# A change to a kernel

A Trainium2 kernel in raw Bass. Each change is traced through the code before it is run; then its result is given, and at the end why.

## The inputs

The reference program's inputs, by name, type and shape:

~~~text
x: float32 [32, 128, 512]
cond_1024: float32 [32, 512]
itok_BxS_2_50255: int32 [32, 128]
L0_cond_router_w: float32 [8, 512]
L0_cond_router_t_w: float32 [8, 512]
L0_cond_router_bias: float32 [8]
L0_cond_sw1: float32 [1024, 512]
L0_cond_sw3: float32 [1024, 512]
L0_cond_sw2: float32 [512, 1024]
L0_cond_rw1: float32 [8, 256, 512]
L0_cond_rw2: float32 [8, 512, 256]
L0_ffn_Wp1: float32 [512, 128]
L0_ffn_bp1: float32 [128]
L0_ffn_Wp2: float32 [128, 8]
L0_ffn_bp2: float32 [8]
L0_ffn_W1: float32 [8, 512, 1024]
L0_ffn_b1: float32 [8, 1024]
L0_ffn_W2: float32 [8, 1024, 512]
L0_ffn_b2: float32 [8, 512]
L0_ffn_Wo: float32 [512, 512]
L0_ffn_bo: float32 [512]
L1_cond_time_maa_k: float32 [512]
L1_cond_time_maa_r: float32 [512]
L1_cond_w_recept: float32 [512, 512]
L1_cond_w_key: float32 [16, 512, 1024]
L1_cond_w_value: float32 [16, 1024, 512]
L1_ffn_wf: float32 [512, 512]
L1_ffn_uf: float32 [512, 512]
L1_ffn_bf: float32 [512]
L1_ffn_wi: float32 [512, 512]
L1_ffn_ui: float32 [512, 512]
L1_ffn_bi: float32 [512]
L1_ffn_wc: float32 [512, 512]
L1_ffn_uc: float32 [512, 512]
L1_ffn_bc: float32 [512]
L1_ffn_wo: float32 [512, 512]
L1_ffn_uo: float32 [512, 512]
L1_ffn_bo: float32 [512]
L1_ffn_in_c: float32 [512]
~~~

## The kernel

This version passes the check below. Parts that the changes do not touch are left out, as marked.

~~~python
import concourse.bass as bass
from concourse import mybir
from contextlib import ExitStack
FP32 = mybir.dt.float32
FP32R = mybir.dt.float32r
BF16 = mybir.dt.bfloat16
I32 = mybir.dt.int32
U32 = mybir.dt.uint32
ALU = mybir.AluOpType
ACT = mybir.ActivationFunctionType
AX = mybir.AxisListType.X
P = 128
NB = 32
NTOK = NB * P
D = 512
DC = D // P
HS = 1024
HC = HS // P
HR = 256
RC = HR // P
ER = 8
EH = 16
CAP = NTOK // EH
RT = 2 * NTOK // P + ER
NSLOT = RT * P
SLOT1, SLOT2, SLOTH, GATE1, GATE2, TOKEN = range(6)
REC = 6
EARLY = 5
ROUTED_BYTES = ER * 4 * HS * 4
AHEAD_BYTES = 4 * D * 4
UNITS = 6
STATE_BYTES = (2 * D + 2 * UNITS * HS + 2 * D + D) * 4
# ... lines 33 to 38 stand in the diff
    eng.wait_ge(sem, n)
def wait_apart(eng, sem, n):
    if isinstance(n, int) and n <= 0:
        return
    eng.wait_ge(sem, n)
    eng.nop(nofuse=True)
def software_pipeline(eng, tiles, stages, unroll=1):
# ... lines 46 to 72 left out
def sems(nc, ctx, prefix, names):
    own = {n[1:]: nc.alloc_semaphore(prefix + n[1:]) for n in names.split() if n[0] == "~"}
    names = " ".join(n for n in names.split() if n[0] != "~")
    made = {n: ctx.enter_context(nc.semaphore(prefix + n)) for n in names.split()}
    def clear():
        numbers = sorted(sem.num for sem in made.values())
        while numbers:
            run = 1
            while run < len(numbers) and numbers[run] == numbers[0] + run:
                run += 1
            nc.sync.sem_clear(range(numbers[0], numbers[0] + run))
            numbers = numbers[run:]
    ctx.callback(clear)
    return made | own
def stage_shared(nc, ins, d, keep):
    G = 8
    TG = NB // G
    NU = 12
# ... lines 91 to 96 stand in the diff
    keep["x"] = nc.alloc_sbuf_tensor_at("s2_x", [P, 4, D], FP32, offset=at - AHEAD_BYTES)
    with ExitStack() as ctx:
        right = lambda n, s, t=FP32: ctx.enter_context(nc.sbuf_tensor("s1_" + n, s, t, side="right"))
        sb = lambda n, s, t=FP32: ctx.enter_context(nc.sbuf_tensor("s1_" + n, s, t))
        ps = lambda n, s, t=FP32: ctx.enter_context(nc.psum_tensor("s1_" + n, s, t))
        S = sems(nc, ctx, "s1_", "const hash_const late_const ~x_in0 ~x_in1 logits_t logits_sum logits bias_ps bias "
# ... lines 103 to 125 left out
        before = sb("before", [P, P], BF16)
# ... lines 127 to 143 left out
        score, sel, oh2 = (scratch[:, n].rearrange("p (e i) -> p e i", e=ER) for n in range(3))
        oh1 = sb("oh1", [P, EH, NB])
        member = sb("member", [P, EH, NB], BF16)
        col = sb("col", [P, 8, NB])
# ... lines 148 to 153 stand in the diff
        in_tile = oh1[:].rearrange("p e i -> p (e i)").bitcast(BF16).rearrange("p (a n) -> p a n", a=NPAIR)
        tile_of = scratch[:].rearrange("p a n -> p (a n)").bitcast(BF16)[:, 0:NPAIR * 2 * RT].rearrange("p (a v t) -> p a v t", a=NPAIR, v=2)
        tile_ge = scratch[:].rearrange("p a n -> p (a n)")[:, 0:RT * ER].rearrange("p (t e) -> p t e", e=ER)
        zero = sb("zero", [P, D])
        place = sb("place", [P, 2, 2, NB])
        lane = sb("lane", [P, 1])
        token_list = sb("token_list", [P, 2, RT])
# ... lines 161 to 163 left out
        ht_hi = sb("ht_hi", [P, HC, TG, P], FP32R)
        ht_lo = sb("ht_lo", [P, HC, TG, P], FP32R)
        o_sb = sb("o_sb", [P, 2, D])
# ... lines 167 to 174 left out
        first_ps = ps("first", [P, D])
# ... lines 176 to 192 left out
        block = ctx.enter_context(nc.Block(no_gpsimd_drain=True))
        @block.sync
        def _(sp):
            sp.dma_start(x_raw, ins["xt_groups"][0]).then_inc(S["xt_in"], 16)
            for half, layer in COLUMNS:
# ... lines 198 to 200 left out
                sp.dma_start(columns[half][layer],
                             ins["sw"][units, :, half * D:(half + 1) * D].rearrange("u p n -> p u n")
                             ).then_inc(S[f"half_in{half}{layer}"], 16)
# ... lines 204 to 256 left out
        def _(act):
# ... lines 258 to 268 left out
            def load_x(g):
# ... lines 270 to 314 left out
            def o_out(g):
# ... lines 316 to 338 left out
        def _(dve):
            done = [0]
            def op(ins_):
                done[0] += 1
                ins_.then_inc(S["dve"], 1)
                dve.wait_ge(S["dve"], done[0])
# ... lines 345 to 393 left out
            def hash_slots():
# ... lines 395 to 397 left out
                pos, keep_, slot = col[:, 2], col[:, 3], col[:, 4]
# ... lines 399 to 434 left out
            tiles_f, end, base, lasts, jump = (cnt_f[:, n] for n in range(5))
# ... lines 436 to 446 left out
            def slots():
                first_tile = no8[:, :, 0]
                slot = t1[:, 0:ER]
# ... lines 450 to 469 left out
                for c, one in ((0, oh1[:, 0:ER]), (1, oh2)):
                    op(dve.tensor_tensor(t2[:, 0:ER], slot, one, ALU.mult))
                    op(dve.tensor_reduce(col[:, c], t2[:, 0:ER].rearrange("p e i -> p i e"), AX, ALU.add))
                    (op, lambda x: signal(x, "rec_done"))[c](dve.tensor_copy(rec[:, :, SLOT1 + c], col[:, c]))
            def places():
                for c in range(2):
                    op(dve.tensor_scalar(hid, rec[:, :, SLOT1 + c], 7, None, ALU.arith_shift_right))
                    op(dve.tensor_copy(place[:, c, 0], hid))
                    op(dve.tensor_scalar(hid, rec[:, :, SLOT1 + c], P - 1, None, ALU.bitwise_and))
                    op(dve.tensor_copy(place[:, c, 1], hid))
# ... lines 480 to 485 stand in the diff
                n = i % TG
                if n == 0:
                    wait_for(dve, S["list_ps"], i // TG)
                for c in range(2):
# ... lines 490 to 493 left out
                    dve.tensor_scalar(tile_of[:, 2 * n + c, 1], tile_no[:, :, 0], tile, float(i), ALU.is_equal,
# ... lines 495 to 502 left out
            def hidden(g, c):
                banks = NG if g else NG0
                if c < HC:
                    dve.wait_ge(S["silu"], g * HC + c + 1)
                    wait_for(dve, S["h_lo"], g * HC + c - 1)
# ... lines 508 to 510 left out
                if c > 0:
                    dve.wait_ge(S["h_hi"], g * HC + c)
                    dve.tensor_tensor(ht_lo[:, c - 1], h[:, (c - 1) % 2], ht_hi[:, c - 1],
                                      ALU.subtract).then_inc(S["h_lo"], 1)
# ... lines 515 to 593 left out
        def _(pe):
# ... lines 595 to 635 left out
            def rank():
# ... lines 637 to 641 left out
            def down(g, lists=0):
                first = isinstance(g, int) and g == 0
# ... lines 644 to 646 left out
                for m in range(TG):
# ... lines 648 to 653 left out
                    wait_for(pe, S["o_ready"], g * TG + m - 1)
                    for k in range(HC):
                        if m == 0:
                            pe.wait_ge(S["h_lo"], g * HC + k + 1)
                        mm = product(pe, o_ps[m % 2][:], (ht_hi[:, k, m], ht_lo[:, k, m]), (sw2_hi[:, k], sw2_lo[:, k]),
                                     k == 0, k == HC - 1)
                    mm.then_inc(S["mm2"], 1)
# ... lines 661 to 701 left out
            list_tokens(G - 1, G - 1)
            down(G - 1, G)
def stage_routed(nc, ins, d, keep):
    with ExitStack() as ctx:
# ... lines 706 to 728 stand in the diff
        LATE_AT = 2
        flat = lambda w, n: w[:, n].rearrange("p k n -> p (k n)")
        last_rows = wo_raw[0:NB].rearrange("b (a n) -> b a n", n=D)
        routed, y, shared = [last_rows[:, 0], last_rows[:, 1]], last_rows[:, 2], last_rows[:, 3]
        pairs = wo_raw[0:1, 0:NB * NB].rearrange("o (i j) -> o i j", j=NB)
        rec = sb("rec", [NB, REC], I32)
        rec_f = rec[:].bitcast(FP32)
# ... lines 736 to 758 left out
        logit_ps = th_bank[0][0:NB, 1, 0, 0:ER]
        key_ps = th_bank[0][0:1, 1, 0, 0:NB]
        block = ctx.enter_context(nc.Block(no_gpsimd_drain=True))
        @block.sync
# ... lines 763 to 768 stand in the diff
                             (batch_no[:], ins["c_batch"])):
                sp.dma_start(dst, src).then_inc(S["params_in"], 16)
            def store(i):
                sp.wait_ge(S["o_ready"], i + 1)
                sp.dma_start(d["routed"][i * P:(i + 1) * P], o_sb[:, i % NI]).then_inc(S[f"o_out{i % NI}"], 16)
            def load(i):
                if i == WO_AT[0] + 1:
                    sp.wait_ge(S["wo_lo"], 1)
                    sp.dma_start(wo_raw[:], ins["square"][1]).then_inc(S["wo_in1"], 16)
                if i == WO_AT[1] + 1:
# ... lines 779 to 794 stand in the diff
                pool.wait_ge(S["tx"], i - NI + 1)
                pool.indirect_dma_start(x[:, i % NI], None, ins["x_rows"],
                                        bass.IndirectOffsetOnAxis(idx[:, i:i + 1].bitcast(U32), 0)
                                        ).then_inc(E[f"tile_in{i % NI}"], 16)
                if i == ER + 2 * NI + 2:
                    pool.wait_ge(S["rec_in"], 16)
                    pool.wait_ge(S["wo_lo"], 2)
                    for n in range(NI):
                        pool.wait_ge(S[f"o_out{n}"], 16 * ER // NI)
# ... lines 804 to 808 left out
        def _(act):
# ... lines 810 to 813 left out
            def gelu(i):
                act.wait_ge(S["mm1"], i + 1)
                wait_for(act, S["th"], i - 1)
                act.activation(h[:, i % 2], h_ps[i % 2][:], ACT.Gelu).then_inc(S["gelu"], 1)
            def h_hi(i):
                act.wait_ge(S["th"], i + 1)
                wait_for(act, S["mm2"], i - 1)
                act.activation(ht_hi[:, i % 2], th_ps[i % 2], ACT.Copy).then_inc(S["h_hi"], 1)
            def o_copy(i):
                act.wait_ge(S["mm2"], i + 1)
                wait_for(act, S[f"o_out{i % NI}"], i // NI * 16)
                act.activation(o_sb[:, i % NI], o_ps[i % 2][:], ACT.Copy).then_inc(S["o_ready"], 1)
            def late_hi(i):
                n = i - LATE_AT
                if 0 <= n < len(LATE):
                    e, layer = LATE[n]
                    act.wait_ge(S[f"w_in{e}"], 16)
                    act.activation(w[:, e, layer, 0], w_raw[e][:, layer, 1], ACT.Copy).then_inc(S["w_hi"], 1)
            def wo_hi(i):
                if i in WO_AT:
                    m = WO_AT.index(i)
                    act.wait_ge(S[f"wo_in{m}"], 16)
                    act.activation(flat(keep["wo_hi"], m), wo_raw[:], ACT.Copy).then_inc(S["wo_hi"], 1)
# ... lines 837 to 845 left out
        def _(dve):
            done = [0]
            def op(ins_):
                done[0] += 1
                ins_.then_inc(S["dve"], 1)
                dve.wait_ge(S["dve"], done[0])
# ... lines 852 to 854 left out
            def x_lo_(i):
                dve.wait_ge(S["x_hi"], i + 1)
                dve.tensor_tensor(x_lo[:, i % 2], tx_ps[i % 2][:], x_hi[:, i % 2], ALU.subtract).then_inc(S["x_lo"], 1)
            def h_lo(i):
                dve.wait_ge(S["h_hi"], i + 1)
                dve.tensor_tensor(ht_lo[:, i % 2], th_ps[i % 2], ht_hi[:, i % 2], ALU.subtract).then_inc(S["h_lo"], 1)
            def late_lo(i):
                n = i - LATE_AT
                if 0 <= n < len(LATE):
                    e, layer = LATE[n]
                    dve.wait_ge(S["w_hi"], n + 1)
                    dve.tensor_tensor(w[:, e, layer, 1], w_raw[e][:, layer, 1], w[:, e, layer, 0],
                                      ALU.subtract).then_inc(S["w_lo"], 1)
            def wo_lo(i):
                if i in WO_AT:
                    m = WO_AT.index(i)
                    dve.wait_ge(S["wo_hi"], m + 1)
                    dve.tensor_tensor(flat(keep["wo_lo"], m), wo_raw[:], flat(keep["wo_hi"], m),
                                      ALU.subtract).then_inc(S["wo_lo"], 1)
            new, rank, halves = turn_f[:, 0], turn_f[:, 1], turn_f[:, 2:4]
            run_no, later, is_last = run_f[:, 0], run_f[:, 1], run_f[:, 2]
            def combine():
                dve.wait_ge(S["params_in"], 16 * 6)
                dve.wait_ge(S["shared_in"], 16)
# ... lines 879 to 905 left out
            def set_order():
                op(dve.tensor_scalar(order[:, 0], key_i[:], 5, None, ALU.arith_shift_right))
                op(dve.tensor_scalar(order[:, 1], key_i[:], NB - 1, None, ALU.bitwise_and))
                op(dve.memset(new, 1.0))
                op(dve.tensor_tensor(new[:, 1:NB], order[:, 0, 1:NB], order[:, 0, 0:NB - 1], ALU.not_equal))
                op(dve.tensor_copy(order[:, 2], new))
            def set_halves():
                op(dve.memset(halves, 1.0))
                op(dve.tensor_tensor_scan(rank, halves[:, 0], new, 0.0, ALU.mult, ALU.add))
                for layer in range(2):
                    op(dve.tensor_scalar(halves[:, layer], rank, 2.0, float(layer), ALU.mult, ALU.add))
                op(dve.tensor_scalar(thirds[:], halves, 11.0, None, ALU.mult))
                op(dve.tensor_scalar(thirds[:], thirds[:], 5, None, ALU.arith_shift_right))
                op(dve.scalar_tensor_tensor(table[0:1, 0:2], thirds[:], -float(NW), halves, ALU.mult, ALU.add))
                op(dve.tensor_scalar(is_last, table[0:1, 1], float(NW - 1), -float(NW), ALU.is_equal, ALU.mult))
                op(dve.tensor_scalar(is_last, is_last, 1.0, None, ALU.add))
                op(dve.tensor_tensor(table[0:1, 3], is_last, table[0:1, 1], ALU.add))
            def pair_runs():
                op(dve.tensor_scalar(run_no, order[:, 0], 1.0, None, ALU.add))
# ... lines 925 to 930 left out
                signal(dve.tensor_tensor(table[0:1, 2], later, order[:, 2], ALU.mult), "ordered")
# ... lines 932 to 957 left out
        def _(pe):
# ... lines 959 to 966 left out
            def turn_x(i):
                pe.wait_ge(E[f"tile_in{i % NI}"], i // NI * 16 + 16)
# ... lines 969 to 972 left out
            def up(i):
# ... lines 974 to 976 left out
                wait_for(pe, S["gelu"], i - 1)
# ... lines 978 to 982 left out
            def turn_h(i):
                pe.wait_ge(S["gelu"], i + 1)
                wait_for(pe, S["h_lo"], i - 1)
# ... lines 986 to 989 left out
                mm.then_inc(S["th"], 1)
            def down(i):
                pe.wait_ge(S["h_lo"], i + 1)
                if EARLY <= i < ER:
                    pe.wait_ge(S["w_lo"], 2 * (i - EARLY) + 2)
                wait_for(pe, S["o_ready"], i - 1)
# ... lines 996 to 999 left out
                mm.then_inc(S["mm2"], 1)
# ... lines 1001 to 1019 left out
            straight(RT, [(2, find_weights), (2, up), (1, turn_x), (3, down), (2, keep_weights), (2, turn_h), (0, choose)])
def stage_choose(nc, ins, d, keep):
    return
def stage_ffn(nc, ins, d, keep):
# ... lines 1024 to 1075 stand in the diff
        h_ps = [ps(f"h_ps{n}", [P, D]) for n in range(2)]
        th_ps = [ps(f"th_ps{n}", [P, DC, P]) for n in range(2)]
        ty_ps = ps("ty_ps", [P, DC, P])
        tz_ps = ps("tz_ps", [P, DC, P])
        z_ps = ps("z_ps", [P, D])
        square_ps = ps("square_ps", [P, D])
        r_ps = th_ps[0][:].rearrange("p k n -> p (k n)")
        block = ctx.enter_context(nc.Block(no_gpsimd_drain=True))
        def batch(eng, i):
            return eng.value_load(order[0:1, 1, bass.ds(i, 1)], min_val=0, max_val=NB - 1)
        def expert(eng, i):
            return eng.value_load(order[0:1, 0, bass.ds(i, 1)], min_val=0, max_val=ER - 1)
        def is_new(eng, i):
            return eng.value_load(order[0:1, 2, bass.ds(i, 1)], min_val=0, max_val=1) > 0
        def slot(eng, layer, i):
            return eng.value_load(table[0:1, layer, bass.ds(i, 1)], min_val=0, max_val=NW - 1)
# ... lines 1092 to 1112 stand in the diff
                sp.dma_start(b1[:], ins["b1"][e].partition_broadcast(P), cond=new).then_inc(S["b1_in"], 16)
            def load_b2(i, n, turn):
                e, new = expert(sp, i), is_new(sp, i)
                wait_apart(sp, S["z_add"], i)
                sp.dma_start(b2[:], ins["b2"][e].partition_broadcast(P), cond=new).then_inc(S["b2_in"], 16)
            def store_x1(i, n, turn):
                b = batch(sp, i)
                wait_apart(sp, S["x1"], i + 1)
                wait_apart(sp, S["dx"], i)
                for p0, p1 in ((0, 112), (112, P - 1)):
                    sp.dma_start(prev[p0 + 1:p1 + 1], x1[p0:p1]).then_inc(S["prev_in"], 16)
                sp.dma_start(prev[0:1], ins["cond"][bass.ds(b, 1)]).then_inc(S["prev_in"], 16)
                sp.dma_start(d["x1"][b], x1[:]).then_inc(S["x1_out"], 16)
                wait_apart(sp, S["xk_sent"], (i - 1) * 16)
                sp.dma_start(hrec[:, n], d["rec"][b]).then_inc(S[f"hrec_in{n}"], 16)
            def store_r(i, n, turn):
                b = batch(sp, i)
                sp.wait_ge(S["r_ready"], i + 1)
                sp.dma_start(d["r"][b], r[:]).then_inc(S["r_out"], 16)
            def load_hashed(i, n, turn):
                if isinstance(i, int) and i == NB - 1:
# ... lines 1134 to 1144 stand in the diff
                    pool.indirect_dma_start(routed[k][:], None, d["routed"],
                                            bass.IndirectOffsetOnAxis(rec[:, n, slot:slot + 1].bitcast(U32), 0)
                                            ).then_inc(S[f"routed{k + 1}_in"], 16)
            def add_base(i, n, turn):
                pool.wait_ge(S["x_in"], i * 16 + 16)
                pool.wait_ge(S["y"], i + 1)
                wait_for(pool, S["base"], i)
# ... lines 1152 to 1154 left out
                pool.tensor_tensor(base[:, n], base_part[:], bo[:], ALU.add).then_inc(S["base"], 1)
            def mix(i, n, turn):
                if not (isinstance(i, int) and i == NB - 1):
                    pool.wait_ge(S["prev_in"], i * 48 + 48)
                    pool.tensor_tensor(dx[:], prev[:], x1[:], ALU.subtract).then_inc(S["dx"], 1)
                    pool.wait_ge(S["dx"], i + 1)
                    pool.tensor_tensor(k_part[:], dx[:], maa_r[:], ALU.mult).then_inc(S["r_part"], 1)
                    pool.wait_ge(S["r_part"], i + 1)
                    wait_for(pool, S["txr"], i)
                    pool.tensor_tensor(xr[:], k_part[:], x1[:], ALU.add).then_inc(S["xr"], 1)
                    pool.wait_ge(S["xr"], i + 1)
                    pool.tensor_tensor(k_part[:], dx[:], maa_k[:], ALU.mult).then_inc(S["k_part"], 1)
                    pool.wait_ge(S["k_part"], i + 1)
                    wait_for(pool, S["xk_sent"], i * 16)
                    pool.tensor_tensor(xk[:], k_part[:], x1[:], ALU.add).then_inc(S["xk"], 1)
                pool.wait_ge(S[f"hrec_in{n}"], turn * 16 + 16)
                wait_apart(pool, S["xk"], i + 1)
                pool.indirect_dma_start(d["hash_in"], bass.IndirectOffsetOnAxis(hrec[:, n, SLOTH:SLOTH + 1].bitcast(U32), 0),
                                        xk[:], None, bounds_check=NTOK - 1, oob_is_err=False).then_inc(S["xk_sent"], 16)
            def scale_bo(i, n, turn):
                if isinstance(i, int) and i == 0:
                    pool.wait_ge(S["params_in"], 48)
                    pool.tensor_scalar(bo[:], bo[:], 0.3, None, ALU.mult).then_inc(S["bo_scaled"], 1)
                    pool.wait_ge(S["bo_scaled"], 1)
            software_pipeline(pool, NB, [(0, gather), (0, scale_bo), (1, add_base), (3, mix)], 2)
        @block.scalar
# ... lines 1181 to 1201 stand in the diff
                                  cond=new).then_inc(S[f"w2_in{k}{n}"], 16)
            def gelu(m):
                def stage(i, n, turn):
                    act.wait_ge(S["h_add"], 2 * i + m + 1)
                    wait_for(act, S["th"], 2 * i + m - 1)
                    act.activation(h[:, m], h_pre[:, m], ACT.Gelu).then_inc(S["gelu"], 1)
                return stage
            def h_hi(m):
                def stage(i, n, turn):
                    act.wait_ge(S["th"], 2 * i + m + 1)
                    wait_for(act, S["mm2"], i)
                    act.activation(ht_hi[:, m * DC:(m + 1) * DC], th_ps[m][:], ACT.Copy).then_inc(S["h_hi"], 1)
                return stage
            def part_hi(dst, src, turned, used, per, name):
                def stage(i, n, turn):
                    act.wait_ge(S[turned], i + 1)
                    wait_for(act, S[used], per * i)
                    act.activation(dst[:], src[:], ACT.Copy).then_inc(S[name], 1)
# ... lines 1220 to 1234 left out
        def _(dve):
            def h_add(m):
                def stage(i, n, turn):
                    dve.wait_ge(S["h_ps"], 2 * i + m + 1)
                    if m == 0:
                        dve.wait_ge(S["b1_in"], i * 16 + 16)
                    wait_for(dve, S["gelu"], 2 * i + m - 1)
# ... lines 1242 to 1244 left out
            def h_lo(m):
                def stage(i, n, turn):
                    dve.wait_ge(S["h_hi"], 2 * i + m + 1)
                    dve.tensor_tensor(ht_lo[:, m * DC:(m + 1) * DC], th_ps[m][:], ht_hi[:, m * DC:(m + 1) * DC],
                                      ALU.subtract).then_inc(S["h_lo"], 1)
                return stage
            def part_lo(dst, src, hi, hi_done, name):
                def stage(i, n, turn):
                    dve.wait_ge(S[hi_done], i + 1)
                    dve.tensor_tensor(dst[:], src[:], hi[:], ALU.subtract).then_inc(S[name], 1)
# ... lines 1255 to 1260 left out
            def x1_(i, n, turn):
                dve.wait_ge(S["mmo"], i + 1)
                dve.wait_ge(S["base"], i + 1)
                wait_for(dve, S["xk"], i)
                wait_for(dve, S["x1_out"], i * 16)
                dve.scalar_tensor_tensor(x1[:], square_ps[:], 0.3, base[:, n], ALU.mult, ALU.add).then_inc(S["x1"], 1)
            def combine(i, n, turn):
                dve.wait_ge(S[f"rec_in{n}"], turn * 16 + 16)
                dve.wait_ge(S["shared_in"], i * 16 + 16)
                dve.wait_ge(S["routed1_in"], i * 16 + 16)
# ... lines 1271 to 1273 left out
                dve.wait_ge(S["routed2_in"], i * 16 + 16)
# ... lines 1275 to 1278 left out
            def last_mix(i, n, turn):
                if isinstance(i, int) and i == NB - 1:
                    dve.wait_ge(S["prev_in"], NB * 48)
                    dve.wait_ge(S["xk"], NB - 1)
                    dve.tensor_tensor(dx[:], prev[:], x1[:], ALU.subtract).then_inc(S["dx"], 1)
                    dve.wait_ge(S["dx"], NB)
                    dve.tensor_tensor(k_part[:], dx[:], maa_r[:], ALU.mult).then_inc(S["r_part"], 1)
                    dve.wait_ge(S["r_part"], NB)
                    dve.wait_ge(S["txr"], NB - 1)
                    dve.tensor_tensor(xr[:], k_part[:], x1[:], ALU.add).then_inc(S["xr"], 1)
                    dve.wait_ge(S["xr"], NB)
                    dve.tensor_tensor(k_part[:], dx[:], maa_k[:], ALU.mult).then_inc(S["k_part"], 1)
                    dve.wait_ge(S["k_part"], NB)
                    dve.wait_ge(S["xk_sent"], (NB - 1) * 16)
                    dve.tensor_tensor(xk[:], k_part[:], x1[:], ALU.add).then_inc(S["xk"], 1)
# ... lines 1294 to 1304 left out
        def _(pe):
            now = {}
            def weights(layer, part, k, c):
                return half[:, bass.ds(now[layer], 1), k, part, c * D:(c + 1) * D].rearrange("p o n -> p (o n)")
            def find_weights(i, n, turn):
                now["up"], now["down"] = slot(pe, 0, i), slot(pe, 1, i)
            def up(m):
                def stage(i, n, turn):
                    if m == 0:
                        pe.wait_ge(S["y_lo"], i + 1)
# ... lines 1315 to 1321 stand in the diff
                return stage
            def turn_h(m):
                def stage(i, n, turn):
                    pe.wait_ge(S["gelu"], 2 * i + m + 1)
                    wait_for(pe, S["h_lo"], 2 * i + m - 1)
                    if m == 0:
                        wait_for(pe, S["r_ready"], min(i - 3, NB) if isinstance(i, int) else i - 3)
                    for k in range(DC):
                        mm = pe.transpose(th_ps[m][:, k], h[:, m, k * P:(k + 1) * P], ident[:])
                    mm.then_inc(S["th"], 1)
                return stage
            def turn(src, ready, dst, free, free_lag, name):
                def stage(i, n, turn):
                    pe.wait_ge(S[ready], i + 1)
                    wait_for(pe, S[free], min(i - free_lag, NB) if isinstance(i, int) else i - free_lag)
                    for k in range(DC):
                        mm = pe.transpose(dst[:, k], src[:, k * P:(k + 1) * P], ident[:])
                    mm.then_inc(S[name], 1)
                return stage
            def down(i, n, turn):
                wait_for(pe, S["z_add"], i)
# ... lines 1343 to 1349 stand in the diff
                mm.then_inc(S["mm2"], 1)
            def square(out, m, parts, name):
                for k in range(DC):
                    mm = product(pe, out, (parts[0][:, k], parts[1][:, k]), (wo_hi[:, m, k], wo_lo[:, m, k]),
                                 k == 0, k == DC - 1)
                mm.then_inc(S[name], 1)
            def times_wo(i, n, turn):
                pe.wait_ge(S["z_lo"], i + 1)
                wait_for(pe, S["x1"], i)
                square(square_ps[:], 0, (z_hi, z_lo), "mmo")
            def receptance(i, n, turn):
                pe.wait_ge(S["xr_lo"], i + 1)
                pe.wait_ge(S["h_lo"], 2 * (min(i + 3, NB - 1) if isinstance(i, int) else i + 3) + 1)
# ... lines 1363 to 1367 left out
def stage_hashed(nc, ins, d, keep):
    with ExitStack() as ctx:
        sb = lambda n, s, t=FP32: ctx.enter_context(nc.sbuf_tensor("s5_" + n, s, t))
        ps = lambda n, s, t=FP32: ctx.enter_context(nc.psum_tensor("s5_" + n, s, t))
        S = sems(nc, ctx, "s5_", "x_in0 x_in1 w1_in w2_in w1_hi w1_lo w2_hi w2_lo tx0 tx1 x_hi0 x_hi1 x_lo0 x_lo1 "
# ... lines 1373 to 1377 left out
        at = nc.sbuf_top
# ... lines 1379 to 1384 left out
        u, first_c, first_r, first_rec = keep["u"], keep["c"], keep["r"], keep["rec"]
        right = lambda n, s, t=FP32: ctx.enter_context(nc.sbuf_tensor("s5_" + n, s, t, side="right"))
# ... lines 1387 to 1398 left out
        o_sb = [o_0, o_1]
# ... lines 1400 to 1405 left out
        ht_hi = sb("ht_hi", [P, HC, CAP], FP32R)
        ht_lo = sb("ht_lo", [P, HC, CAP], FP32R)
# ... lines 1408 to 1416 left out
        def _(sp):
            def load_x(m):
# ... lines 1419 to 1460 left out
        def _(act):
# ... lines 1462 to 1486 left out
            def h_hi(q):
# ... lines 1488 to 1524 left out
        def _(dve):
# ... lines 1526 to 1543 left out
            def h_lo(q):
# ... lines 1545 to 1619 left out
def stage_recurrent(nc, ins, d, keep, out):
    with ExitStack() as ctx:
        sb = lambda n, s, t=FP32: ctx.enter_context(nc.sbuf_tensor("s6_" + n, s, t))
        ps = lambda n, s, t=FP32: ctx.enter_context(nc.psum_tensor("s6_" + n, s, t))
        S = sems(nc, ctx, "s6_", "params_in wo_in wo_hi wo_lo rec_in ~y_in r_in r_sig x2 tx x_raw x_hi x_lo xpart "
                 "gates added acted ig fc c tc c_hi c_lo uo_in ct_ready const_ps const "
                 "p_hi p_lo p_ps p_add p_tanh x1_in0 x1_in1 x1_in2 x1_in3 p_out out0 out1 out2 out3")
        H = keep["hashed"]
        ctx.enter_context(nc.sbuf_tensor("s6_loaded_ahead", [P, STATE_BYTES // 4], FP32, side="right"))
# ... lines 1629 to 1639 left out
        bo = sb("bo", [P, D])
# ... lines 1641 to 1644 left out
        rec, r = keep["rec"], keep["r"]
# ... lines 1646 to 1892 left out
def lay_out(x, cond_1024, itok_BxS_2_50255, L0_cond_router_w, L0_cond_router_t_w, L0_cond_router_bias, L0_cond_sw1,
# ... lines 1894 to 1916 left out
    a.update(wp1=chunked(L0_ffn_Wp1), wp2=L0_ffn_Wp2, bp1=L0_ffn_bp1[:, None], bp2=L0_ffn_bp2,
             w1=by_expert(L0_ffn_W1), w2=by_expert(L0_ffn_W2), b1=L0_ffn_b1, b2=L0_ffn_b2,
             square=np.stack([square(L0_ffn_Wo), square(L1_cond_w_recept.T)]), bo=L0_ffn_bo, maa_k=L1_cond_time_maa_k,
             maa_r=L1_cond_time_maa_r, cond=cond_1024)
    gate_x = np.concatenate([square(w.T) for w in (L1_ffn_wc, L1_ffn_wi, L1_ffn_wf)], 1)
    gate_w = [L1_ffn_uc, L1_ffn_ui, L1_ffn_uf, L1_ffn_wo]
    a.update(w1h=by_expert(L1_cond_w_key), w2h=by_expert(L1_cond_w_value),
             gate_x=gate_x.reshape(P, EH, -1).swapaxes(0, 1),
             gate_w=np.stack([square(w.T).reshape(P, 2, HS) for w in gate_w]).swapaxes(1, 2).reshape(-1, P, HS),
             gate_bias=np.stack([L1_ffn_bc, L1_ffn_bi, L1_ffn_bf]), uo=chunked(L1_ffn_uo.T).reshape(P, -1),
             bo_r=L1_ffn_bo, in_c=L1_ffn_in_c)
    a.update(constants())
    return a
def build(nc, ins, out):
    with ExitStack() as ctx:
# ... lines 1932 to 1936 left out
        keep = {"ident": ctx.enter_context(nc.sbuf_tensor("ident", [P, P], FP32)),
                "route": ctx.enter_context(nc.sbuf_tensor("route", [P, 2, RT], I32)),
                "order": ctx.enter_context(nc.sbuf_tensor("order", [1, 3, NB], I32))}
# ... lines 1940 to 1958 left out
    ins = {n: nc.dram_tensor("in_" + n, shape, dtype, kind="ExternalInput").ap() for n, (shape, dtype) in SHAPES.items()}
# ... lines 1960 to 1962 left out
~~~

## The check

Each version is built for the chip and then run in the instruction-level simulator with its race detector on. The run must end, and the outputs must be finite and agree with the reference within bounds. A version can fail by a data race, a semaphore race, a deadlock, NaN or inf, wrong values, a read of memory that it has not written, or a refusal by the build. The simulator fills memory that was never written with NaN and refuses most reads of bytes that still belong to an earlier tile.

## Change 1, to the kernel above

~~~diff
--- before.py
+++ after.py
@@ -33,6 +33,10 @@
 EPS = 1e-9
 DVE_BIG = 3.0e38
 NW = 3
+CHECKED = (40, 48, 56, 64, RT)
+CHOICE_BYTES = DC * D * 4
+FIRST_BYTES = (D + 16) * 4
+HALF_BYTES = NW * DC * 2 * HS * 4
 def wait_for(eng, sem, n):
     if isinstance(n, int) and n <= 0:
         return
@@ -91,6 +95,16 @@
     d["w"] = nc.dram_tensor("mid_w", [2 * ER + 2, P, DC, 2, HS], FP32, kind="Internal").ap()
     raw_experts = ins["rw"].rearrange("e p (l n) -> p e l n", l=2)
     keep["table"] = nc.alloc_sbuf_tensor("table", [1, 4, NB], I32, side="right")
+    keep["rec"] = nc.alloc_sbuf_tensor("first_rec", [P, REC], I32, side="right")
+    keep["unused_by"] = nc.alloc_sbuf_tensor("unused_by", [1, 2, len(CHECKED)], I32, side="right")
+    at = nc.sbuf_top - HALF_BYTES
+    keep["half"] = nc.alloc_sbuf_tensor_at("s4_half", [P, NW, DC, 2, HS], FP32R, offset=at)
+    at = nc.sbuf_top - ROUTED_BYTES - AHEAD_BYTES - CHOICE_BYTES
+    for n, name in enumerate(("shared", "bo", "maa_k", "maa_r")):
+        keep["s4_" + name] = nc.alloc_sbuf_tensor_at("s4_" + name, [P, D], FP32, offset=at + n * D * 4)
+    at -= FIRST_BYTES
+    keep["s4_x"] = nc.alloc_sbuf_tensor_at("s4_x", [P, D], FP32, offset=at)
+    keep["s4_rec"] = nc.alloc_sbuf_tensor_at("s4_rec", [P, 2, REC], I32, offset=at + D * 4)
     at = nc.sbuf_top - ROUTED_BYTES
     keep["w"] = nc.alloc_sbuf_tensor_at("s2_w", [P, ER, 2, 2, HS], FP32R, offset=at)
     keep["w_raw"] = [nc.alloc_sbuf_tensor_at(f"s2_raw{e}", [P, 2, 2, HS], FP32, offset=at + e * 4 * HS * 4) for e in range(ER)]
@@ -148,6 +162,7 @@
         cnt_i = sb("cnt_i", [P, ER], I32)
         cnt_f = sb("cnt_f", [P, 6, ER])
         tile_e = sb("tile_e", [P, RT])
+        reached = sb("reached", [1, 2, len(CHECKED)])
         rec = sb("rec", [P, NB, REC], I32)
         rec_f = rec[:].bitcast(FP32)
         NPAIR = 2 * TG
@@ -480,6 +495,13 @@
                 op(dve.tensor_tensor(tile_ge, tile_no[:], end[:, None, :].to_broadcast([P, RT, ER]), ALU.is_ge))
                 op(dve.tensor_reduce(tile_e[:], tile_ge, AX, ALU.add))
                 op(dve.tensor_scalar(keep["route"][0:1, 1], tile_e[0:1], float(ER - 1), None, ALU.min))
+                for n, last_expert in enumerate((3, 5)):
+                    for k, tiles in enumerate(CHECKED):
+                        op(dve.tensor_scalar(reached[:, n, k:k + 1], end[0:1, last_expert:last_expert + 1], float(tiles),
+                                             None, ALU.is_le))
+                op(dve.tensor_copy(keep["unused_by"][:, :, 0:1], reached[:, :, 0:1]))
+                op(dve.tensor_tensor(keep["unused_by"][:, :, 1:], reached[:, :, 1:], reached[:, :, 0:len(CHECKED) - 1],
+                                     ALU.subtract))
                 op(dve.tensor_copy(lane[:], token_no[:, 0:1]))
                 op(dve.tensor_tensor_scan(iota[:], ones[:], ones[:], -1.0, ALU.mult, ALU.add))
             def one_hots(i):
@@ -706,23 +728,28 @@
         sb = lambda n, s, t=FP32: ctx.enter_context(nc.sbuf_tensor("s2_" + n, s, t))
         ps = lambda n, s, t=FP32: ctx.enter_context(nc.psum_tensor("s2_" + n, s, t))
         S = sems(nc, ctx, "s2_", "w_in5 w_in6 w_in7 w_hi w_lo wo_in0 wo_in1 wo_hi wo_lo tx x_hi x_lo mm1 "
-                 "gelu th h_hi h_lo mm2 o_ready o_out0 o_out1 o_out2 o_out3 "
+                 "gelu th h_hi h_lo mm2 o_ready ~o_out0 ~o_out1 ~o_out2 ~o_out3 "
+                 "~s4_rec_in0 ~s4_shared_in ~s4_x_in ~s4_params_in ~s4_w1_in0 ~s4_w1_in1 ~s4_w2_in00 ~s4_w2_in10 "
                  "y_ready rec_in shared_in params_in ~rows_in dve turned turned_read nav nav_gelu logits shifted prob_e "
                  "key key_turned key_read logits_read ordered")
         E = keep["early"]
+        keep["routed"] = S
+        half = keep["half"]
         idx, slots = keep["route"][:, 0], keep["route"][0:1, 1]
         order, table = keep["order"], keep["table"]
         ident = keep["ident"]
         w, w_raw, x = keep["w"], keep["w_raw"], keep["x"]
         ctx.enter_context(nc.sbuf_tensor("s2_loaded_ahead", [P, (ROUTED_BYTES + AHEAD_BYTES) // 4], FP32, side="right"))
+        right = lambda n, s, t=FP32: ctx.enter_context(nc.sbuf_tensor("s2_" + n, s, t, side="right"))
         NI = 4
         x_hi = sb("x_hi", [P, 2, DC, P], FP32R)
         x_lo = sb("x_lo", [P, 2, DC, P], FP32R)
         h = sb("h", [P, 2, HR])
         ht_hi = sb("ht_hi", [P, 2, RC, P], FP32R)
         ht_lo = sb("ht_lo", [P, 2, RC, P], FP32R)
-        o_sb = sb("o_sb", [P, NI, D])
-        wo_raw = sb("wo_raw", [P, DC * D])
+        wo_raw = right("wo_raw", [P, DC * D])
+        right("s4_first", [P, FIRST_BYTES // 4])
+        o_sb = right("o_sb", [P, NI, D])
         WO_AT = (5, 9)
         raw_experts = ins["rw"].rearrange("e p (l n) -> p e l n", l=2)
         LATE = [(e, layer) for e in range(EARLY, ER) for layer in range(2)]
@@ -763,6 +790,8 @@
         def _(sp):
             for e in range(EARLY, ER):
                 sp.dma_start(w_raw[e][:, :, 1], raw_experts[:, e]).then_inc(S[f"w_in{e}"], 16)
+            for n in range(2):
+                sp.wait_ge(E[f"o_out{n}"], 16 * NB // 2)
             sp.dma_start(wo_raw[:], ins["square"][0]).then_inc(S["wo_in0"], 16)
             for dst, src in ((wp1[:], ins["wp1"]), (wp2[:], ins["wp2"]), (bp1[:], ins["bp1"]),
                              (bp2[:], ins["bp2"].partition_broadcast(NB)), (number[:], ins["c_eight"]),
@@ -779,16 +808,32 @@
                     sp.wait_ge(S["wo_lo"], 2)
                     sp.wait_ge(E["rec_out"], 16)
                     sp.dma_start(rec[:], d["rec"][:, P - 1, :]).then_inc(S["rec_in"], 16)
-                    for n in range(2):
-                        sp.wait_ge(E[f"o_out{n}"], 16 * NB // 2)
                     sp.dma_start(shared, d["shared"][:, P - 1, :]).then_inc(S["shared_in"], 16)
+                if i == CHECKED[0] - 4:
+                    sp.wait_ge(S["ordered"], 1)
+                    for dst, src in (("bo", "bo"), ("maa_k", "maa_k"), ("maa_r", "maa_r")):
+                        sp.dma_start(keep["s4_" + dst][:], ins[src].partition_broadcast(P)).then_inc(S["s4_params_in"], 16)
+                    b = sp.value_load(order[0:1, 1, 0:1], min_val=0, max_val=NB - 1)
+                    sp.dma_start(keep["s4_x"][:], ins["x_rows"].rearrange("(b p) n -> b p n", p=P)[b]).then_inc(S["s4_x_in"], 16)
+                    sp.dma_start(keep["s4_shared"][:], d["shared"][b]).then_inc(S["s4_shared_in"], 16)
+                    sp.dma_start(keep["s4_rec"][:, 0], d["rec"][b]).then_inc(S["s4_rec_in0"], 16)
+                if i + 1 in CHECKED:
+                    for layer in range(2):
+                        load_first(layer, CHECKED.index(i + 1))
                 if i == RT // 2:
                     for n in range(2):
                         sp.wait_ge(E[f"part_out{n}"], 16 * ER * 4)
                     sp.wait_ge(E["zero_out"], 16 * (NB + 1))
+            def load_first(layer, n):
+                unused = sp.value_load(keep["unused_by"][0:1, layer, n:n + 1], min_val=0, max_val=1) > 0
+                e = sp.value_load(order[0:1, 0, 0:1], min_val=0, max_val=ER - 1)
+                s = sp.value_load(table[0:1, layer, 0:1], min_val=0, max_val=NW - 1)
+                sp.wait_ge(S["mm2"], CHECKED[n])
+                for k, name in enumerate((("s4_w1_in0", "s4_w1_in1"), ("s4_w2_in00", "s4_w2_in10"))[layer]):
+                    sp.dma_start(half[:, bass.ds(s, 1), 2 * k:2 * k + 2].bitcast(FP32),
+                                 d["w"][bass.ds(2 * e + 2 + layer, 1), :, 2 * k:2 * k + 2].rearrange("o p k s n -> p o k s n"),
+                                 cond=unused).then_inc(S[name], 16)
             straight(RT, [(0, store), (0, load)])
-            for n in range(NI):
-                sp.wait_ge(S[f"o_out{n}"], 16 * RT // NI)
         @block.gpsimd
         def _(pool):
             for i in range(NI, RT):
@@ -1024,52 +1069,51 @@
     with ExitStack() as ctx:
         sb = lambda n, s, t=FP32: ctx.enter_context(nc.sbuf_tensor("s4_" + n, s, t))
         ps = lambda n, s, t=FP32: ctx.enter_context(nc.psum_tensor("s4_" + n, s, t))
-        S = sems(nc, ctx, "s4_", "params_in rec_in0 rec_in1 hrec_in0 hrec_in1 shared_in x_in ~routed1_in ~routed2_in b1_in b2_in "
-                 "w1_in0 w1_in1 w2_in00 w2_in01 w2_in10 w2_in11 "
+        S = sems(nc, ctx, "s4_", "rec_in1 hrec_in0 hrec_in1 ~routed1_in ~routed2_in b1_in b2_in "
+                 "w2_in01 w2_in11 "
                  "part_y y base x_plus_y bo_scaled ty y_hi y_lo h_ps h_add gelu th h_hi "
                  "h_lo mm2 z_add tz z_hi z_lo mmo x1 x1_out prev_in dx k_part xk r_part xr ~xk_sent txr xr_hi "
                  "xr_lo mmr r_ready ~r_out hashed_in hashed_hi")
+        R = keep["routed"]
+        S = S | {n: R["s4_" + n] for n in ("rec_in0", "shared_in", "x_in", "params_in", "w1_in0", "w1_in1", "w2_in00", "w2_in10")}
         keep["ffn"] = S
         ident = keep["ident"]
-        keep["rec"] = nc.alloc_sbuf_tensor("first_rec", [P, REC], I32, side="right")
         at = nc.sbuf_top - 2 * D * 4
         ahead = lambda n, k, t=FP32R: nc.alloc_sbuf_tensor_at("s5_" + n, [P, DC, HS], t, offset=at - k * DC * HS * 4)
         keep["w1_lo"], keep["w1_hi"], keep["w1_raw"] = ahead("w1_lo", 1), ahead("w1_hi", 2), ahead("w1_raw", 3, FP32)
         right = lambda n, s, t=FP32: ctx.enter_context(nc.sbuf_tensor("s4_" + n, s, t, side="right"))
-        half = right("half", [P, NW, DC, 2, HS], FP32R)
+        right("half", [P, HALF_BYTES // 4])
+        half = keep["half"]
         r = right("r", [P, D])
+        y_hi = right("y_hi", [P, DC, P], FP32R)
+        y_lo = right("y_lo", [P, DC, P], FP32R)
+        h_pre = right("h_pre", [P, 2, D])
+        h = right("h", [P, 2, D])
+        ht_hi = right("ht_hi", [P, HC, P], FP32R)
+        ht_lo = right("ht_lo", [P, HC, P], FP32R)
+        z = right("z", [P, D])
+        z_hi = right("z_hi", [P, DC, P], FP32R)
+        z_lo = right("z_lo", [P, DC, P], FP32R)
+        b1 = right("b1", [P, HS])
+        b2 = right("b2", [P, D])
+        base = right("base", [P, 2, D])
+        y_part = right("y_part", [P, D])
+        right("first", [P, (CHOICE_BYTES + FIRST_BYTES) // 4])
+        shared, bo, maa_k, maa_r = (keep["s4_" + n] for n in ("shared", "bo", "maa_k", "maa_r"))
+        x, rec = keep["s4_x"], keep["s4_rec"]
+        prev = right("prev", [P, D])
+        dx = right("dx", [P, D])
+        k_part = right("k_part", [P, D])
+        xk = right("xk", [P, D])
         order = keep["order"]
         table = keep["table"]
-        rec = sb("rec", [P, 2, REC], I32)
         rec_f = rec[:].bitcast(FP32)
         hrec = sb("hrec", [P, 2, REC], I32)
-        shared = sb("shared", [P, D])
-        x = sb("x", [P, D])
         routed = [sb(f"routed{n}", [P, D]) for n in range(2)]
-        y_part = sb("y_part", [P, D])
         y = sb("y", [P, D])
         base_part = sb("base_part", [P, D])
-        base = sb("base", [P, 2, D])
-        b1 = sb("b1", [P, HS])
-        b2 = sb("b2", [P, D])
-        bo = sb("bo", [P, D])
-        maa_k = sb("maa_k", [P, D])
-        maa_r = sb("maa_r", [P, D])
         wo_hi, wo_lo = keep["wo_hi"], keep["wo_lo"]
-        y_hi = sb("y_hi", [P, DC, P], FP32R)
-        y_lo = sb("y_lo", [P, DC, P], FP32R)
-        h_pre = sb("h_pre", [P, 2, D])
-        h = sb("h", [P, 2, D])
-        ht_hi = sb("ht_hi", [P, HC, P], FP32R)
-        ht_lo = sb("ht_lo", [P, HC, P], FP32R)
-        z = sb("z", [P, D])
-        z_hi = sb("z_hi", [P, DC, P], FP32R)
-        z_lo = sb("z_lo", [P, DC, P], FP32R)
         x1 = sb("x1", [P, D])
-        prev = sb("prev", [P, D])
-        dx = sb("dx", [P, D])
-        k_part = sb("k_part", [P, D])
-        xk = sb("xk", [P, D])
         xr = sb("xr", [P, D])
         xr_hi = sb("xr_hi", [P, DC, P], FP32R)
         xr_lo = sb("xr_lo", [P, DC, P], FP32R)
@@ -1092,21 +1136,23 @@
         @block.sync
         def _(sp):
             def load_rec(i, n, turn):
+                if isinstance(i, int) and i == 0:
+                    return
                 b = batch(sp, i)
                 wait_for(sp, S["y"], i - 1)
                 sp.dma_start(rec[:, n], d["rec"][b]).then_inc(S[f"rec_in{n}"], 16)
             def load_shared(i, n, turn):
+                if isinstance(i, int) and i == 0:
+                    return
                 b = batch(sp, i)
                 wait_for(sp, S["part_y"], i)
                 sp.dma_start(shared[:], d["shared"][b]).then_inc(S["shared_in"], 16)
             def load_x(i, n, turn):
+                if isinstance(i, int) and i == 0:
+                    return
                 b = batch(sp, i)
                 wait_apart(sp, S["x_plus_y"], i)
                 sp.dma_start(x[:], ins["x_rows"].rearrange("(b p) n -> b p n", p=P)[b]).then_inc(S["x_in"], 16)
-            def load_params(i, n, turn):
-                if isinstance(i, int) and i == 0:
-                    for dst, src in ((bo, "bo"), (maa_k, "maa_k"), (maa_r, "maa_r")):
-                        sp.dma_start(dst[:], ins[src].partition_broadcast(P)).then_inc(S["params_in"], 16)
             def load_b1(i, n, turn):
                 e, new = expert(sp, i), is_new(sp, i)
                 wait_apart(sp, S["h_add"], 2 * i)
@@ -1134,11 +1180,14 @@
                     sp.wait_ge(S["mm2"], NB)
                     sp.dma_start(keep["w1_raw"][:], ins["w1h"][0]).then_inc(S["hashed_in"], 16)
             software_pipeline(sp, NB, [(0, load_rec), (2, load_b2), (1, load_b1), (3, store_x1), (2, load_hashed),
-                                       (0, load_shared), (0, load_x), (0, load_params), (5, store_r)], 2)
+                                       (0, load_shared), (0, load_x), (5, store_r)], 2)
             sp.wait_ge(S["x1_out"], 16 * NB)
         @block.gpsimd
         def _(pool):
             def gather(i, n, turn):
+                if isinstance(i, int) and i == 0:
+                    for m in range(4):
+                        pool.wait_ge(R[f"o_out{m}"], 16 * RT // 4)
                 pool.wait_ge(S[f"rec_in{n}"], turn * 16 + 16)
                 for k, slot in enumerate((SLOT1, SLOT2)):
                     wait_apart(pool, S[("part_y", "y")[k]], i)
@@ -1181,21 +1230,19 @@
         def _(act):
             def load_w1(i, n, turn):
                 if isinstance(i, int) and i == 0:
-                    e, s = expert(act, 0) + 1, slot(act, 0, 0)
-                    cond = None
-                else:
-                    e = act.value_load(table[0:1, 2, bass.ds(i - 1, 1)], min_val=0, max_val=ER)
-                    s = act.value_load(table[0:1, 3, bass.ds(i - 1, 1)], min_val=0, max_val=NW - 1)
-                    cond = e > 0
+                    return
+                e = act.value_load(table[0:1, 2, bass.ds(i - 1, 1)], min_val=0, max_val=ER)
+                s = act.value_load(table[0:1, 3, bass.ds(i - 1, 1)], min_val=0, max_val=NW - 1)
+                cond = e > 0
                 wait_for(act, S["mm2"], i - 1)
                 wait_apart(act, S["h_ps"], 2 * i - 1)
                 for k in range(2):
                     act.dma_start(half[:, bass.ds(s, 1), 2 * k:2 * k + 2].bitcast(FP32), d["w"][bass.ds(2 * e, 1), :, 2 * k:2 * k + 2].rearrange("o p k s n -> p o k s n"),
                                   cond=cond).then_inc(S[f"w1_in{k}"], 16)
             def load_w2(i, n, turn):
+                if isinstance(i, int) and i == 0:
+                    return
                 e, new, s = expert(act, i), is_new(act, i), slot(act, 1, i)
-                if isinstance(i, int) and i == 0:
-                    act.wait_ge(S["y"], 1)
                 wait_apart(act, S["h_ps"], 2 * i)
                 for k in range(2):
                     act.dma_start(half[:, bass.ds(s, 1), 2 * k:2 * k + 2].bitcast(FP32), d["w"][bass.ds(2 * e + 3, 1), :, 2 * k:2 * k + 2].rearrange("o p k s n -> p o k s n"),
@@ -1315,7 +1362,7 @@
                     wait_for(pe, S["h_add"], 2 * i + m - 1)
                     for k in range(DC):
                         if m == 0 and k % 2 == 0:
-                            pe.wait_ge(S[f"w1_in{k // 2}"], i * 16 + 16)
+                            pe.wait_ge(S[f"w1_in{k // 2}"], (i + len(CHECKED)) * 16)
                         mm = product(pe, h_ps[m][:], (y_hi[:, k], y_lo[:, k]),
                                      (weights("up", 0, k, m), weights("up", 1, k, m)), k == 0, k == DC - 1)
                     mm.then_inc(S["h_ps"], 1)
@@ -1343,7 +1390,7 @@
                 for k in range(HC):
                     if k % DC == 0:
                         pe.wait_ge(S["h_lo"], 2 * i + k // DC + 1)
-                        pe.wait_ge(S[f"w2_in{k // DC}{n}"], turn * 16 + 16)
+                        pe.wait_ge(S[f"w2_in{k // DC}{n}"], (turn + (1 if n else len(CHECKED))) * 16)
                     mm = product(pe, z_ps[:], (ht_hi[:, k], ht_lo[:, k]),
                                  (weights("down", 0, k // 2, k % 2), weights("down", 1, k // 2, k % 2)),
                                  k == 0, k == HC - 1)
~~~

### Trace

1. Hunks in order.
 - Constants: CHECKED=(40,48,56,64,72), since RT = 2*4096/128+8 = 72; CHOICE_BYTES=8192; FIRST_BYTES=2112; HALF_BYTES=3*4*2*1024*4=98304.
 - `stage_shared`: `first_rec` moves earlier; new `unused_by`; fixed-offset `s4_half`, four [P, D] choice buffers, `s4_x`, `s4_rec`.
 - `reached` is new, and vector code fills `unused_by`.
 - `stage_routed`: o_out semaphores and eight s4 semaphores become own ("~"); `wo_raw` and `o_sb` go to the right side, with a hole `s4_first` between them.
 - Sync: the o_out waits of stage 1 move to the start; at i=36 it loads stage-4 parameters; at i=39,47,55,63,71 it calls `load_first`; the final o_out wait goes.
 - `stage_ffn`: many buffers become right-side; trip-0 loads are dropped; `gather` waits for o_out; the `up` and `down` weight counts shift by the CHECKED loads.

2. Semaphore counts of the conditional loads. `load_first` runs five times for each layer, and each call adds 16 to each of two semaphores. `w1_in0` and `w1_in1` stand at 80 after stage 2. `up` waits `(i + len(CHECKED)) * 16`: 80 at i=0, 96 at i=1 after one `load_w1`, 576 at i=31. `down` with n=0 waits `(turn + 5) * 16`: 80 at turn 0, 96 at turn 1, when one `load_w2` with n=0 (i=2) has run. With n=1 it waits `(turn + 1) * 16`, as before. These counts agree.

3. Does exactly one load per layer move data? `reached[n,k]` is `end[...] <= tiles`, monotone in k. The `tensor_copy` takes k=0 and the subtract gives first differences. With `end` at most 72 the last entry is reached, so exactly one entry is 1. The operands are [1,1], [1,2,1] and [1,2,4] views starting at partition 0, legal on VectorE, and each is wrapped in `op`, which waits for completion. This part is sound.

4. The counts for the other early loads. `s4_params_in` gets three increments of 16 = 48, which `scale_bo` waits for. `s4_x_in`, `s4_shared_in` and `s4_rec_in0` each get 16, equal to the trip-0 waits. `load_rec` for i=2 then raises `rec_in0` to 32 = turn 1. They agree.

5. Where the choice buffers lie. Stage 2's right side, from the top: 131072+8192 for `s2_loaded_ahead`, then `wo_raw` of 4*512*4 = 8192, then 2112 for `s4_first`. The four choice buffers start at top-147456, exactly `wo_raw`; `s4_x` and `s4_rec` sit in the hole. So the i=36 loads overwrite `wo_raw`, with its `last_rows` and `pairs` views. `sp.wait_ge(S["ordered"], 1)` stands before them. The `ordered` signal comes on the write of `table[0:1, 2]`, late in the choosing. The other readers of those rows are in lines left out; the printed code shows no read after `ordered`.

6. Moved DRAM reads. `d["shared"][b]` at i=36 follows the o_out waits at the start of the block; `d["rec"][b]` follows `E["rec_out"]`, waited on the path that loads `rec`. `d["w"]` is read from i=39, after the `part_out` waits at `i == RT // 2` = 36. `d["routed"]` is read in `gather`, which now waits for all four o_out at 16*18. Those orders hold.

7. Where `s4_half` lies. At allocation, `at = nc.sbuf_top - HALF_BYTES`, and `s2_w` starts at the same `sbuf_top` minus 131072, because allocations at a given offset stand between. An expert in `w` takes 4*1024*4 = 16384 bytes, so `half` starts 32768 bytes into `w`, at expert 2. One half slot is 4*2*1024*4 = 32768 bytes, two experts. So slot 0 covers experts 2 and 3, slot 1 covers 4 and 5, slot 2 covers 6 and 7. The overlap is deliberate; the question is whether each layer's target slot is the one whose experts are checked.

8. The checked experts are `enumerate((3, 5))`: layer 0 is released by `end[3]`, layer 1 by `end[5]`. That suits layer 0 in slot 0 and layer 1 in slot 1. The actual slots come from `s = sp.value_load(table[0:1, layer, 0:1]`.
 Working `set_halves` for element 0: `new[0]` is 1.0 by the memset (the not_equal writes only from 1). `tensor_tensor_scan(rank, halves[:, 0], new, 0.0, ALU.mult, ALU.add)` gives 1*0+1 = 1. The `iota` scan with initial -1.0 would be the form that starts at 0. So rank is 1 and the halves are 2*1+0 = 2 and 2*1+1 = 3. `thirds` is 22>>5 = 0 and 33>>5 = 1. The table becomes 2-0 = 2 for layer 0 and 3-3 = 0 for layer 1.

9. Consequence for layer 1: slot 0, experts 2 and 3, released when `end[5]` is passed. Experts come in rising tile order (`tile_e` counts how many ends lie at or below the tile), so 2 and 3 are finished. Safe.

10. Consequence for layer 0: slot 2, experts 6 and 7, released when `end[3]` is at or below the checked count. With 64 full-tile equivalents over eight experts plus padding, `end[3]` for roughly even routing is near 36, so the first check at 40 probably fires. Does anything else hold it? The only wait is `sp.wait_ge(S["mm2"], CHECKED[n])`, which covers tiles 0 to 39. Tiles of experts 6 and 7 come later, and `float(ER - 1), None, ALU.min` assigns all trailing tiles to expert 7, so tile 71 uses expert 7 or lies in it. TensorE therefore still reads `w[:, 6]` and `w[:, 7]` after tile 40.

11. Does TensorE wait for that DMA? Its printed waits in `up`, `turn_h` and `down` of stage 2 name gelu, h_lo, w_lo and o_ready; none names an `s4_w1_in`. Those semaphores are first waited on in stage 4's `up`. The Trainium skill's page on DMA says the ordering available is the completion semaphore, and its overview says engines synchronize only through semaphores. Thus the DMA write of 32768 bytes per partition and the matmul weight reads are unordered. Even if `end[3]` passed only at 48, 56 or 64, tiles through 71 still follow. Only a release at 72 would escape, needing experts 0 to 3 to hold nearly everything. On a chip the values would also be wrong, since the expert weights are replaced, but the race is met when the two accesses occur.

12. Remaining places, briefly. `x`, `rec`, `shared` in stage 4 take the fixed buffers, and the placeholder `right("first", ...)` has to land on them. Above it: 98304+2048 (r) +16384 (y_hi, y_lo) +8192 (h_pre, h) +32768 (ht) +2048+16384 (z) +4096+2048 (b1, b2) +4096+2048 = 147456 if h_pre and h are counted once at 4096 each. Adding up: 98304+2048=100352, 116736, 124928, 141312 if ht_hi and ht_lo are 4096 each (8192), so 133120 is right; z 2048 gives 135168, z parts 2*2048 bring 139264.

13. Correcting step 12: a [P, DC, P] tile is 4*128*4 = 2048 bytes, so y_hi and y_lo add 4096. The sum is 98304+2048+4096+8192+8192+2048+4096+4096+2048+4096+2048 = 139264, which equals 131072+8192. The placeholder lies exactly over the fixed buffers.

14. Weighing: counts, layout and DRAM orders close. The fault is the slot of layer 0: slot 2 is written on the release of expert 3, while experts 6 and 7 are still to be read, with no semaphore between. It arises for any ordinary routing. The forecast is that the race detector reports the conditional weight load against TensorE's reads of those experts; wrong values would be the symptom on a chip.

Verdict before the run: it fails with a data race (chance of passing: 5 in 100).

### Result

The version failed with a data race.

~~~text
RaceCondition: Single-core race (core 0)
WRITE(s4_half_49) without proper synchronization with prior op READ(s2_w_56) which is PE instruction #3452, but this WRITE is only synchronized with PE instructions through #3431. The current op is SDMA packets on HWDGE queue of SP (qSPDynamicHW) engines 0,1,2,3,4,5,6,7,8,9,10,11,12,13,14,15 (#208 on engine 0).
Prior Instruction I-10438 :  PE Matmult out=[dt.float32@s2_o0_set:[[512, 128], [1, 512]]] in=[dt.float32r@s2_w_56_set:R[PE_tmp_10428][[32768, 128], [1, 512]], dt.float32r@s2_ht_lo_set:[[512, 128], [1, 128]]] start_tensor_calc=False stop_tensor_calc=False tile_size=(128, 128) tile_position=(0, 0) 
Current Instruction I-4115 :  SP DMACopy out=[dt.float32@s4_half_49_set:R[SP_tmp_4097][[24576, 128], [1, 4096]], R64[SP_bcreg0_lo:SP_bcreg0_hi]] in=[dt.float32@mid_w_set:R[SP_tmp_4113][[8192, 128], [1, 4096]], R64[SP_bcreg0_lo:SP_bcreg0_hi]] queue=qSPDynamicHW mode=Copy oob_is_err=False cce_op=AluOpType.bypass single_packet=False ant_dge_precooked=True  update:S[s2_s4_w1_in0]+=16
~~~

## Trying a fix

Steps 8, 10 and 11 found it: the `s2_s4_w1_in0` write to `s4_half` is synchronised only through PE #3431, the `s2_w` read is #3452. `enumerate((3, 5))` needs layers 0 and 1 in slots 0 and 1, so `rank` must start at 0; releasing on `end[7]` would forfeit early loading.

~~~diff
--- before.py
+++ after.py
@@ -957,5 +957,5 @@
             def set_halves():
                 op(dve.memset(halves, 1.0))
-                op(dve.tensor_tensor_scan(rank, halves[:, 0], new, 0.0, ALU.mult, ALU.add))
+                op(dve.tensor_tensor_scan(rank, halves[:, 0], new, -1.0, ALU.mult, ALU.add))
                 for layer in range(2):
                     op(dve.tensor_scalar(halves[:, layer], rank, 2.0, float(layer), ALU.mult, ALU.add))
~~~

The first run gets halves 0 and 1, hence slots 0 and 1: experts 2 and 3 released by `end[3]`, 4 and 5 by `end[5]`. Up to eight runs give halves 0 to 15, for which the multiply by 11 and shift by 5 still divide by three exactly. `table[0:1, 3]` follows as slot 2. The risk lies in left-out uses of `rank`, and in stage 4 faults that the early stop hid; the printed counts and layout close. Chance of passing: 88 in 100.

The patched version passed the check.

The pass confirms the repair under this routing: it cures the fault, adds no wait and keeps every early load; on a chip it was not run. Two phrases of the try overstate. "needs layers 0 and 1 in slots 0 and 1" is too strict for layer 1, whose slot 0 was safe too. "would forfeit early loading" holds for layer 0 at most. Left-out lines that might use `rank` stay unread, though nothing failed there.

## Why change 1 failed

The rule that decides comes from the code: the end that releases a load must be that of the last expert under the slot that it writes, or of a later expert. Before the change the scan from 0.0 was harmless, as `half` was allocated in `stage_ffn`, where any starting slot served. On a chip the load would replace weights still needed (not run); the Trainium skill says engines are ordered only through semaphores.

The trace in hindsight. The forecast was right, and by the real cause. Steps 7, 8 and 10 decided it.

Step 12 is false: "+16384 (y_hi, y_lo)", "32768 (ht)" and "16384 (z)" are 4096, 8192 and 4096 bytes, and "= 147456" should be 139264. Its running total reaches 139264 only by accident: "133120 is right" still holds the 16384 for y_hi and y_lo, 12288 too much, and b1, b2, base and y_part, 12288 bytes together, are never added. Step 13 gives that total correctly.

Step 5 rested on left-out lines for the readers after `ordered`, and step 10 guessed that the check at 40 fires; the message does not say which call it was. The pass of the patched version leaves the counts, layout and `ordered` doubts without a simulator failure. The trace named no second fault, and none showed.

To carry over. When a load is moved ahead into memory that another stage still uses, compute which slot the index table really holds at its first entry, and check that the release condition implies that every tenant of that slot has been used for the last time.
